# Two-row interleaved layout for x, its masks and factors, with a rebalanced load and scaling schedule across the SP, Activation and Vector queues

A Trainium2 kernel in raw Bass, reviewed for correctness before it was run.

## The reference

~~~python
import numpy as np
import jax
import jax.numpy as jnp
def _softmax(x, axis=-1):
    return jax.nn.softmax(x, axis=axis)
def _gelu(x):
    return jax.nn.gelu(x, approximate=True)
def _silu(x):
    return jax.nn.silu(x)
def _sigmoid(x):
    return jax.nn.sigmoid(x)
def _layernorm(x, axis=-1, eps=1e-5):
    m = jnp.mean(x, axis=axis, keepdims=True)
    v = jnp.var(x, axis=axis, keepdims=True)
    return (x - m) / jnp.sqrt(v + eps)
def _scatter_add(tgt, idx, src, axis=0):
    return tgt.at[idx].add(src)
def _segment_sum(src, seg, n):
    return jax.ops.segment_sum(src, seg, n)
kernel_name = 'mk_adj_resnorm_d1_adj_256_247aac'
def setup_inputs(seed: int = 0):
    np.random.seed(seed)
    _w = jnp.asarray
    def _rec_inputs():
        import jax
        import jax.numpy as jnp
        _gk = jax.random.key(seed)
        x = -0.0005207 + 1.001 * jax.random.normal(jax.random.fold_in(_gk, 1), (8192, 256), jnp.float32)
        _w = (1.0 + jnp.arange(8192, dtype=jnp.float32)) ** -0.5
        _w = _w / _w.mean()
        _pij = jnp.clip(0.00390625 * _w[:, None] * _w[None, :], 0.0, 1.0)
        _a = jax.random.uniform(jax.random.fold_in(_gk, 2), (8192, 8192)) < _pij
        _af = _a.astype(jnp.float32)
        adj = _af
        return x, adj
    x, adj = _rec_inputs()
    def _L0_gnn_setup():
        import jax, jax.numpy as jnp
        import numpy as np
        N = 8192
        IN_DIM = 512
        HID = 256
        REL_DIM = 256
        key = jax.random.key(seed)
        ks = jax.random.split(key, 8)
        s = 1.0 / np.sqrt(IN_DIM)
        return {'relation': jax.random.normal(ks[0], (N, REL_DIM), dtype=jnp.float32), 'context': jax.random.normal(ks[1], (N, IN_DIM), dtype=jnp.float32), 'adj_tensor': jax.random.randint(ks[2], (N, N), 0, 2).astype(jnp.float32), 'W_common': jax.random.normal(ks[3], (HID, IN_DIM), dtype=jnp.float32) * s, 'w_left': jax.random.normal(ks[4], (HID,), dtype=jnp.float32) * (1.0 / np.sqrt(HID)), 'b_left': jax.random.normal(ks[5], (), dtype=jnp.float32) * 0.01, 'w_right': jax.random.normal(ks[6], (HID,), dtype=jnp.float32) * (1.0 / np.sqrt(HID)), 'b_right': jax.random.normal(ks[7], (), dtype=jnp.float32) * 0.01}
    _L0_gnn_all = _L0_gnn_setup()
    _L0_gnn_in = {k: v for k, v in _L0_gnn_all.items() if k in ('context', 'W_common', 'w_left', 'b_left', 'w_right', 'b_right', )}
    del _L0_gnn_all
    return {
        "x": x,
        "adj": adj,
        "L0_gnn_context": _L0_gnn_in["context"],
        "L0_gnn_W_common": _L0_gnn_in["W_common"],
        "L0_gnn_w_left": _L0_gnn_in["w_left"],
        "L0_gnn_b_left": _L0_gnn_in["b_left"],
        "L0_gnn_w_right": _L0_gnn_in["w_right"],
        "L0_gnn_b_right": _L0_gnn_in["b_right"],
    }
def reference(x, adj, L0_gnn_context, L0_gnn_W_common, L0_gnn_w_left, L0_gnn_b_left, L0_gnn_w_right, L0_gnn_b_right):
    import jax
    import jax.numpy as jnp
    def _L0_gnn_ref(relation, context, adj_tensor, W_common, w_left, b_left, w_right, b_right):
        import jax, jax.numpy as jnp
        import numpy as np
        N = 8192
        IN_DIM = 512
        HID = 256
        REL_DIM = 256
        in_fts = context @ W_common.T
        left = in_fts @ w_left + b_left
        right = in_fts @ w_right + b_right
        logits = left[:, None] + right[None, :]
        logits = jnp.where(logits >= 0, logits, 0.2 * logits)
        logits = jnp.where(adj_tensor <= 0.0, -jnp.inf, logits)
        coefs = jax.nn.softmax(logits, axis=-1)
        x = coefs @ relation
        return jax.nn.relu(x)
    x = _layernorm(x + _L0_gnn_ref(x, L0_gnn_context, adj, L0_gnn_W_common, L0_gnn_w_left, L0_gnn_b_left, L0_gnn_w_right, L0_gnn_b_right), axis=-1)
    return x
_drawn_inputs = setup_inputs
def setup_inputs(seed=0):
    import zlib
    import numpy as np
    out = dict(_drawn_inputs(seed))
    spreads = {}
    factors = {}
    for name, (base, spread) in spreads.items():
        noise = np.random.default_rng([zlib.crc32(name.encode()), seed]).standard_normal(out[name].shape)
        drawn = base * np.exp(spread * noise) if base else spread * noise
        out[name] = jnp.asarray(drawn.astype(out[name].dtype))
    for name, factor in factors.items():
        out[name] = (out[name] * factor).astype(out[name].dtype)
    return out
~~~

## The kernel before

This version passed the check below.

~~~python
import math
import concourse.bass as bass
from concourse import mybir
from contextlib import ExitStack
F32 = mybir.dt.float32
F16 = mybir.dt.float16
I32 = mybir.dt.int32
ALU = mybir.AluOpType
ACT = mybir.ActivationFunctionType
AX = mybir.AxisListType
def build(nc, x, adj, ctx_in, w_common, w_left, b_left, w_right, b_right, out):
    N, D = x.shape
    CIN = ctx_in.shape[1]
    HID = w_common.shape[0]
    P = 128
    Q = 4
    B = P // Q
    NQ = N // Q
    JB = NQ // B
    NS = N // B
    SG = P // B
    NG = N // P
    XL = D + 8
    XW = XL
    NB = 4
    NY = 4
    CT = 8
    NCH = JB // CT
    XCH = [(0, 16), (16, 32), (32, 48), (48, 56), (56, 64)]
    NX = len(XCH)
    SW = 8
    LB = 4
    NLB = NG // LB
    LW = LB * SG
    NPL = 12
    NHI = 2
    HB = JB // 2
    WSCALE = 2.0 ** 10
    FSCALE = 2.0 ** 14
    PSCALE = 2.0 ** 15
    KEEP = 2.0 ** 126
    BIG = 2.0 ** 100
    SPREAD = 10.0
    SLOPE = 0.2
    EPS = 1e-5
    FLOOR = -1e28
    GEN = 19
    stack = ExitStack()
    with stack:
        def sb(name, shape, dt=F32):
            return stack.enter_context(nc.sbuf_tensor(name, shape, dt))
        def sem(name):
            return stack.enter_context(nc.semaphore(name))
        X = sb("X", [P, JB, XW])
        T = sb("T", [P, 2, JB, P])
        xs2 = sb("xs2", [P, HB, D])
        strip = sb("strip", [P, NB, NQ])
        gw = sb("gw", [P, NQ])
        arow = sb("arow", [P, NS])
        ident = sb("ident", [P, P])
        ones = sb("ones", [B, P])
        R = sb("R", [P, Q, B])
        r = sb("r", [P, JB])
        E = sb("E", [P, JB + LW])
        Et = sb("Et", [P, JB + LW])
        word = sb("word", [P, JB + LW])
        L = sb("L", [P, LB, SG])
        F = sb("F", [P, JB])
        Fx = sb("Fx", [P, JB])
        SS = sb("SS", [P, JB // SW])
        rT = sb("rT", [P, JB])
        wcol = sb("wcol", [P, 2, HID // P])
        bias = sb("bias", [P, 2])
        small = sb("small", [P, 80])
        y = xs2[:, 0:NY, :]
        xrow = xs2[:, NY:NY + 2, :]
        junk_row = xs2[:, NY + 2, :]
        lctx01 = gw[:, :].rearrange("p (g k) -> p g k", k=CIN)
        lctx = xs2[:, 8:16, :].rearrange("p j d -> p (j d)").rearrange("p (g k) -> p g k", k=CIN)
        ljunk = xs2[:, 16:20, :].rearrange("p j d -> p (j d)").rearrange("p (b k) -> p b k", k=CIN)
        Xflat = X[:, :, :].rearrange("p j w -> p (j w)")
        X16 = Xflat.bitcast(F16).rearrange("p (j w) -> p j w", w=2 * XW)
        T16 = T[:, :, :, :].rearrange("p b j m -> p (b j m)").bitcast(F16).rearrange(
            "p (b j m e) -> p b j m e", b=2, j=JB, e=2)
        word16 = word[:, :].bitcast(F16).rearrange("p (j e) -> p j e", e=2)
        Thalf = [T[:, o, :, :].rearrange("p j m -> p (j m)") for o in range(2)]
        CW = CT * CIN
        ctx_home = [Thalf[1][:, 0:CW], Thalf[1][:, CW:2 * CW], Thalf[0][:, 0:CW], Thalf[0][:, CW:2 * CW]]
        ctx_home += [Xflat[:, c * CW:(c + 1) * CW] for c in range(4)]
        cstage = [home.rearrange("p (t k) -> p t k", k=CIN) for home in ctx_home]
        xs1 = Thalf[1].rearrange("p (j d) -> p j d", d=D)
        W = strip[:, 3, 0:2 * CIN].rearrange("p (h k) -> p h k", h=2)
        wrep = strip[:, 3, 2 * CIN:2 * CIN + 4 * P].rearrange("p (c h m) -> p c h m", c=2, h=2)
        def xrows(j, n=1):
            half = xs2 if j < HB else xs1
            rows = half[:, j % HB:j % HB + n, :]
            return rows if n > 1 else rows.rearrange("p j d -> p (j d)")
        order = list(range(JB - 1, -1, -1))
        when = {j: i for i, j in enumerate(order)}
        mx2, ssx = small[:, 0:2], small[:, 2:3]
        amx = small[:, 4:7]
        cap, flag, zero, warm = (small[:, c:c + 1] for c in range(8, 12))
        pe2, sc = small[:, 14:15], small[:, 15:16]
        half = small[:, 16:17].bitcast(I32)
        power = small[:, 17:18]
        mnq, m1, mn, nmax, c4 = small[:, 18:19], small[:, 19:20], small[:, 20:21], small[:, 21:22], small[:, 22:26]
        nb1, nb2 = small[:, 26:27], small[:, 27:28]
        mxc, diag = small[0:3, 28:29], small[0:3, 29:32]
        c1, c2, bsum = small[:, 64:65], small[:, 65:66], small[:, 74:75]
        l4, S4 = small[:, 66:70], small[:, 70:74]
        lw = slice(JB, JB + LW)
        def st(c, o):
            return small[:, 32 + 8 * o + c:33 + 8 * o + c]
        psum2 = stack.enter_context(nc.psum_tensor("ps", [P, 2, 512], F32))
        ps = [psum2[:, i, :] for i in range(2)]
        pt = stack.enter_context(nc.psum_tensor("pt", [P, 512], F32))
        vl = stack.enter_context(nc.psum_tensor("vl", [P, CIN], F32))
        tab = stack.enter_context(nc.psum_tensor("tab", [P, NQ], F32))
        gw16 = gw[:, :].bitcast(F16)
        s_id = sem("identity_ready")
        s_one = sem("ones_ready")
        s_w = sem("weights_in")
        s_wc = sem("weight_vectors_in")
        s_b = sem("biases_in")
        s_ctx = [sem(f"context_in{s}") for s in range(NCH)]
        s_lc = sem("group_context_in")
        s_const = sem("selectors_ready")
        s_ld = sem("left_dots_done")
        s_lm = sem("left_by_strip_ready")
        s_lb = sem("left_on_all_quadrants")
        s_la = sem("left_read")
        s_lx = sem("left_exponent_ready")
        s_le = sem("left_exponentials_ready")
        s_lw = sem("left_word_steps")
        s_x = [sem(f"x_in{c}") for c in range(NX)]
        s_wrep = sem("w_replicated")
        s_v = sem("v_ready")
        s_dot = sem("dots_done")
        s_lr = sem("right_ready")
        s_stat = sem("r_extremes_by_partition")
        s_bc = sem("maxima_transposed")
        s_dg = sem("maxima_on_diagonal")
        s_all = sem("maxima_on_all_partitions")
        s_amx = sem("maxima_copied")
        s_set = sem("vector_setup_steps")
        s_arg = sem("exponents_ready")
        s_exp = sem("exponentials_ready")
        s_word = sem("word_steps")
        s_gt = sem("general_table_steps")
        s_tab = sem("tables_ready")
        s_ss = sem("x_square_sums")
        s_sc = sem("x_scale_steps")
        s_Fx = sem("x_factors_ready")
        s_xh = sem("x_high_ready")
        s_xl = sem("x_low_ready")
        s_xf = sem("x_scaled_in_place")
        s_xp = sem("x_low_ready_by_pool")
        s_one_col = sem("ones_column_steps")
        s_adj = [sem(f"adj_in{b}") for b in range(NB)]
        s_m = sem("mask_or_exponentials_ready")
        s_p = sem("words_masked")
        s_t = sem("words_transposed")
        s_mm = sem("products_done")
        s_z = sem("general_exponents_ready")
        s_gen = sem("general_steps")
        s_pack = sem("general_pack_steps")
        s_wrel = sem("general_first_exponential")
        s_xr = [sem(f"xrow_in{o}") for o in range(2)]
        s_rd = sem("reciprocal_ready")
        s_y = sem("quotient_ready")
        s_res = sem("residual_ready")
        s_nm = sem("mean_ready")
        s_var = sem("variance_ready")
        s_ve = sem("variance_eps_ready")
        s_rstd = sem("rstd_ready")
        s_nmr = sem("shift_ready")
        s_out = sem("rows_normalised")
        s_store = [sem(f"rows_stored{o}") for o in range(NY)]
        block = stack.enter_context(nc.Block())
        def strip_quarter(queue, n, q):
            queue.dma_start(strip[q * B:(q + 1) * B, n % NB, :],
                            adj[n * B:(n + 1) * B, q * NQ:(q + 1) * NQ]).then_inc(s_adj[n % NB], 16)
        def x_quarter(queue, c, q):
            j0, j1 = XCH[c]
            queue.dma_start(xrows(j0, j1 - j0)[q * B:(q + 1) * B, :, :],
                            x[q * NQ + j0 * B:q * NQ + j1 * B, :].rearrange("(j p) d -> p j d", p=B)).then_inc(s_x[c], 16)
        @block.sync
        def _(sp):
            def load_strip(n):
                for q in (0, 2, 1, 3):
                    strip_quarter(sp, n, q)
            def store(g):
                sp.wait_ge(s_out, g + 1)
                sp.dma_start(out[g * P:(g + 1) * P, :], y[:, g % NY, :]).then_inc(s_store[g % NY], 16)
            def load_xrow(g):
                if g >= 2:
                    sp.wait_ge(s_res, g - 1)
                sp.dma_start(xrow[:, g % 2, :], x[g * P:(g + 1) * P, :]).then_inc(s_xr[g % 2], 16)
            def load_left_rows(b):
                rows = ctx_in[b * LB * P:(b + 1) * LB * P, :].rearrange("(g p) k -> p g k", p=P)
                sp.dma_start(lctx01 if b < 2 else lctx, rows).then_inc(s_lc, 16)
            def load_context(c):
                sp.dma_start(cstage[c], ctx_in.rearrange("(p j) k -> p j k", p=P)[:, c * CT:(c + 1) * CT, :]).then_inc(
                    s_ctx[c], 16)
            sp.dma_start(W, w_common.rearrange("(p h) k -> p h k", p=P)).then_inc(s_w, 16)
            for c, v in enumerate((w_right, w_left)):
                sp.dma_start(wcol[:, c, :], v.rearrange("(p h) -> p h", p=P)).then_inc(s_wc, 16)
            for c in range(2):
                load_context(c)
            load_left_rows(0)
            for c in range(2, NCH):
                load_context(c)
            for c, v in enumerate((b_right, b_left)):
                sp.dma_start(bias[:, c:c + 1], v.broadcast_to([P, 1])).then_inc(s_b, 16)
            sp.wait_ge(s_v, 2)
            for n in range(NB):
                load_strip(n)
            sp.wait_ge(s_dot, 2 * CT)
            for c in range(NX):
                for q in (0, 3) if c < 2 else (0,):
                    x_quarter(sp, c, q)
            sp.wait_ge(s_ld, LB)
            load_left_rows(1)
            for n in range(NS):
                g, k = divmod(n, SG)
                if n + NB < NS:
                    sp.wait_ge(s_t, n + 1)
                    load_strip(n + NB)
                if n == 2 * NB - 1:
                    sp.wait_ge(s_xl, JB - NPL)
                    sp.wait_ge(s_xp, NPL)
                    for h in range(2):
                        load_xrow(h)
                if n % LW == 12 and n // LW + 2 < NLB:
                    b = n // LW + 2
                    sp.wait_ge(s_ld, LB * b)
                    load_left_rows(b)
                if k == 2 and g >= 2:
                    load_xrow(g)
                if k == 2 and g >= 3:
                    store(g - 3)
            for g in range(NG - 3, NG):
                store(g)
            for o in range(NY):
                sp.wait_ge(s_store[o], 16 * (NG // NY))
        @block.gpsimd
        def _(pool):
            nc.gpsimd.memset(ident[:, :], 0.0).then_inc(s_id, 1)
            nc.gpsimd.memset(ones[:, :], 1.0).then_inc(s_one, 1)
            nc.gpsimd.memset(power, -0.5).then_inc(s_one, 1)
            nc.gpsimd.memset(zero, 0.0).then_inc(s_one, 1)
            pool.wait_ge(s_id, 1)
            nc.gpsimd.affine_select(out=ident[:, :], in_=ident[:, :], compare_op=ALU.not_equal, fill=1.0, base=0,
                                    pattern=[[-1, P]], channel_multiplier=1).then_inc(s_id, 1)
            pool.wait_ge(s_Fx, 1)
            pool.wait_ge(s_xl, JB - NPL)
            XB = 4
            for j in range(NPL - XB, -1, -XB):
                rows = xrows(j, XB)
                pool.wait_ge(s_xh, when[j] + 1)
                nc.gpsimd.tensor_tensor(rows, rows,
                                        Fx[:, j:j + XB].rearrange("p (j c) -> p j c", c=1).broadcast_to([P, XB, D]),
                                        ALU.mult).then_inc(s_xf, 1)
                pool.wait_ge(s_xf, (NPL - j) // XB)
                nc.gpsimd.tensor_tensor(X16[:, j:j + XB, XL:XL + D], rows, X16[:, j:j + XB, 0:D],
                                        ALU.subtract).then_inc(s_xp, XB)
            pool.wait_ge(s_one, 2)
            for g in range(NG):
                o = g % NY
                pool.wait_ge(s_var, g + 1)
                nc.gpsimd.tensor_scalar(st(4, o), st(3, o), 1.0 / D, EPS, ALU.mult, ALU.add).then_inc(s_ve, 1)
                pool.wait_ge(s_ve, g + 1)
                nc.gpsimd.tensor_tensor(st(5, o), st(4, o), power, ALU.pow).then_inc(s_rstd, 1)
                pool.wait_ge(s_rstd, g + 1)
                nc.gpsimd.tensor_tensor(st(6, o), st(2, o), st(5, o), ALU.mult).then_inc(s_nmr, 1)
        @block.tensor
        def _(pe):
            pe.wait_ge(s_w, 16)
            pe.wait_ge(s_wrep, 1)
            for c, v in enumerate((ps[0], vl)):
                for h in range(2):
                    m = nc.tensor.matmul(v[:, 0:CIN], wrep[:, c, h, :], W[:, h, :], start=(h == 0), stop=(h == 1))
                m.then_inc(s_v, 1)
            def spread_left(b):
                pe.wait_ge(s_lm, b + 1)
                if b >= 2:
                    pe.wait_ge(s_la, b - 1)
                nc.tensor.matmul(pt[:, 0:LW], R[:, :, :].rearrange("p q i -> p (q i)"),
                                 L[:, :, :].rearrange("p g s -> p (g s)"), start=True, stop=True).then_inc(s_lb, 1)
            pe.wait_ge(s_const, 3)
            spread_left(0)
            pe.wait_ge(s_id, 2)
            pe.wait_ge(s_one, 2)
            pe.wait_ge(s_stat, 2)
            nc.tensor.transpose(pt[0:2, P:2 * P], mx2, ident[:, :]).then_inc(s_bc, 1)
            pe.wait_ge(s_dg, 1)
            nc.tensor.matmul(pt[:, 2 * P:2 * P + 2], ones[0:2, :], diag[0:2, 0:2], start=True, stop=True).then_inc(s_all, 1)
            pe.wait_ge(s_sc, 1)
            nc.tensor.transpose(pt[0:1, P:2 * P], ssx, ident[:, :]).then_inc(s_bc, 1)
            pe.wait_ge(s_dg, 2)
            nc.tensor.matmul(pt[:, 2 * P:2 * P + 1], ones[0:1, :], mxc[0:1, :], start=True, stop=True).then_inc(s_all, 1)
            pe.wait_ge(s_one_col, 2)
            for g in range(NG):
                o = g % 2
                pe.wait_ge(s_t, (g + 1) * SG)
                if g >= 2:
                    pe.wait_ge(s_y, g - 1)
                for i, jb in enumerate(order if g == 0 else range(JB)):
                    hi, lo = T16[:, o, jb, :, 1], T16[:, o, jb, :, 0]
                    if g == 0:
                        pe.wait_ge(s_xh, i + 1)
                    nc.tensor.matmul(ps[o][:, 0:D + 1], hi, X16[:, jb, 0:D + 1], start=(i == 0), stop=False)
                    if g > 0:
                        nc.tensor.matmul(ps[o][:, 0:D + 1], hi, X16[:, jb, XL:XL + D + 1], start=False, stop=False)
                    m = nc.tensor.matmul(ps[o][:, 0:D + 1], lo, X16[:, jb, 0:D + 1], start=False,
                                         stop=(g > 0 and i == JB - 1))
                    if i == JB // 4 and g % LB == 2 and g // LB + 1 < NLB:
                        spread_left(g // LB + 1)
                if g == 0:
                    for i, jb in enumerate(order):
                        if jb < NPL:
                            pe.wait_ge(s_xp, NPL - jb)
                        else:
                            pe.wait_ge(s_xl, when[jb] + 1)
                        m = nc.tensor.matmul(ps[o][:, 0:D + 1], T16[:, o, jb, :, 1], X16[:, jb, XL:XL + D + 1],
                                             start=False, stop=(i == JB - 1))
                m.then_inc(s_mm, 1)
        @block.scalar
        def _(act):
            act.wait_ge(s_one, 3)
            nc.scalar.activation(warm, zero, ACT.Exp)
            act.wait_ge(s_ctx[NCH - 3], 16)
            for c in range(2):
                for q in (1, 2):
                    x_quarter(nc.scalar, c, q)
            act.wait_ge(s_arg, 2)
            nc.scalar.activation(E[:, :], E[:, :], ACT.Exp, scale=1.0 - SLOPE).then_inc(s_exp, 1)
            act.wait_ge(s_arg, 3)
            nc.scalar.activation(F[:, :], F[:, :], ACT.Exp).then_inc(s_exp, 1)
            act.wait_ge(s_set, 2)
            general = act.value_load(flag.bitcast(I32)[0:1, 0:1])
            def rest_of_x(c):
                for q in (1, 2, 3):
                    x_quarter(nc.scalar, c, q)
            def square_sums(c):
                act.wait_ge(s_x[c], 64)
                for j in range(XCH[c][0], XCH[c][1], SW):
                    nc.scalar.activation(Xflat[:, j * XW:j * XW + SW * D], xrows(j, SW).rearrange("p j d -> p (j d)"), ACT.Square,
                                         accum_out=SS[:, j // SW:j // SW + 1]).then_inc(s_ss, 1)
            def high_part(j):
                act.wait_ge(s_Fx, 1)
                nc.scalar.activation(X16[:, j, 0:D], xrows(j), ACT.Copy, scale=Fx[:, j:j + 1]).then_inc(s_xh, 1)
            def left_exponentials(b):
                act.wait_ge(s_lx, b)
                nc.scalar.activation(E[:, lw], E[:, lw], ACT.Exp, scale=1.0 - SLOPE).then_inc(s_le, 1)
            def quotient(g, o, turn):
                act.wait_ge(s_rd, g + 1)
                if not isinstance(turn, int) or turn > 0:
                    act.wait_ge(s_store[o], turn * 16)
                nc.scalar.activation(y[:, o, :], ps[o % 2][:, 0:D], ACT.Relu, scale=st(0, o)).then_inc(s_y, 1)
            def variance(g, o):
                act.wait_ge(s_res, g + 1)
                nc.scalar.activation(st(2, o), st(1, o), ACT.Copy, scale=-1.0 / D).then_inc(s_nm, 1)
                act.wait_ge(s_nm, g + 1)
                if not isinstance(g, int) or g >= 1:
                    act.wait_ge(s_var, g)
                nc.scalar.activation(junk_row, y[:, o, :], ACT.Square, bias=st(2, o),
                                     accum_out=st(3, o)).then_inc(s_var, 1)
            def normalise(g, o):
                act.wait_ge(s_nmr, g + 1)
                nc.scalar.activation(y[:, o, :], y[:, o, :], ACT.Identity, scale=st(5, o),
                                     bias=st(6, o)).then_inc(s_out, 1)
            def keep(n):
                s = strip[:, n % NB, :]
                act.wait_ge(s_adj[n % NB], 64 * (n // NB + 1))
                nc.scalar.activation(s, s, ACT.Relu, scale=KEEP).then_inc(s_m, 1)
            def exponentials(n, b):
                s = strip[:, b, :]
                act.wait_ge(s_z, n + 1)
                nc.scalar.activation(gw[:, :], s, ACT.Exp, bias=nb2, scale=-SLOPE * BIG).then_inc(s_wrel, 1)
                nc.scalar.activation(s, s, ACT.Exp, bias=nb1, scale=-BIG).then_inc(s_m, 1)
            def general_steps(it):
                for u in range(NY):
                    for k in range(SG):
                        late = not isinstance(it, int) or it * NY + u >= 2
                        o, turn = (u + 2) % NY, it - (1 if u < 2 else 0)
                        if late and k == 1:
                            quotient(it * NY + u - 2, o, turn)
                        if late and k == 2:
                            variance(it * NY + u - 2, o)
                        if late and k == 3:
                            normalise(it * NY + u - 2, o)
                        exponentials((it * NY + u) * SG + k, k % NB)
            with act.If(general == 0):
                rest_of_x(2)
                keep(0)
                keep(1)
                rest_of_x(3)
                keep(2)
                keep(3)
                rest_of_x(4)
                for c in range(NX):
                    square_sums(c)
                for n in range(NB, NS):
                    g, k = divmod(n, SG)
                    if k == 3 and g >= 2:
                        quotient(g - 2, (g - 2) % NY, (g - 2) // NY)
                    if k == 0 and g >= 3:
                        variance(g - 3, (g - 3) % NY)
                    if k == 1 and g >= 3:
                        normalise(g - 3, (g - 3) % NY)
                    if n < 2 * NB:
                        for j in order[(n - NB) * 13:(n - NB + 1) * 13]:
                            high_part(j)
                    keep(n)
                    if n == 2 * NB - 1:
                        for j in order[NB * 13:JB]:
                            high_part(j)
                    if n % LW == 0:
                        left_exponentials(n // LW)
                variance(NG - 3, (NG - 3) % NY)
                normalise(NG - 3, (NG - 3) % NY)
            with act.Else():
                for c in range(2, NX):
                    rest_of_x(c)
                for c in range(NX):
                    square_sums(c)
                for j in order:
                    high_part(j)
                general_steps(0)
                general_steps(1)
                with act.Fori(2, NG // NY) as it:
                    general_steps(it)
            for g in range(NG - 2, NG):
                quotient(g, g % NY, g // NY)
                variance(g, g % NY)
                normalise(g, g % NY)
        @block.vector
        def _(dve):
            dve.wait_ge(s_wc, 32)
            for c in range(2):
                for h in range(2):
                    m = nc.vector.tensor_copy(wrep[:, c, h, :], wcol[:, c, h:h + 1].broadcast_to([P, P]))
            m.then_inc(s_wrep, 1)
            dve.wait_ge(s_id, 2)
            nc.vector.tensor_reduce(R[:, 0, :], ident[:, :].rearrange("p (q i) -> p i q", q=Q), AX.X,
                                    ALU.add).then_inc(s_const, 1)
            nc.vector.tensor_reduce(S4, ident[:, :].rearrange("p (q i) -> p q i", q=Q), AX.X, ALU.add).then_inc(s_const, 1)
            dve.wait_ge(s_const, 1)
            nc.vector.tensor_copy(R[:, 1:Q, :], R[:, 0:1, :].broadcast_to([P, Q - 1, B])).then_inc(s_const, 1)
            def left_dot(b, q, rows, junk):
                nc.vector.scalar_tensor_tensor(out=junk, in0=rows[:, q, :], scalar=1.0, in1=vl[:, :], op0=ALU.mult,
                                               op1=ALU.mult, accum_out=l4[:, q:q + 1]).then_inc(s_ld, 1)
            def left_by_strip(b):
                dve.wait_ge(s_ld, b * LB + LB)
                nc.vector.tensor_tensor(L[:, :, :], l4.rearrange("p (g c) -> p g c", c=1).broadcast_to([P, LB, SG]),
                                        S4.rearrange("p (c s) -> p c s", c=1).broadcast_to([P, LB, SG]),
                                        ALU.mult).then_inc(s_lm, 1)
            dve.wait_ge(s_v, 1)
            for c in range(NCH):
                dve.wait_ge(s_ctx[c], 16)
                for t in range(CT):
                    j = c * CT + t
                    if j >= 4:
                        dve.wait_ge(s_dot, j - 3)
                    k = j % 4
                    nc.vector.scalar_tensor_tensor(out=tab[:, k * CIN:(k + 1) * CIN], in0=cstage[c][:, t, :], scalar=1.0,
                                                   in1=ps[0][:, 0:CIN], op0=ALU.mult, op1=ALU.mult,
                                                   accum_out=r[:, j:j + 1]).then_inc(s_dot, 1)
                if c == 2:
                    dve.wait_ge(s_dot, (c + 1) * CT)
                    dve.wait_ge(s_v, 2)
                    dve.wait_ge(s_lc, 16)
                    for q in range(LB):
                        left_dot(0, q, lctx01, tab[:, q * CIN:(q + 1) * CIN])
                    dve.wait_ge(s_const, 3)
                    left_by_strip(0)
            rmax, nrmin = amx[:, 0:1], amx[:, 1:2]
            dve.wait_ge(s_b, 32)
            nc.vector.tensor_tensor(bsum, bias[:, 0:1], bias[:, 1:2], ALU.add).then_inc(s_set, 1)
            dve.wait_ge(s_dot, JB)
            nc.vector.tensor_reduce(mx2[:, 0:1], r[:, :], AX.X, ALU.max).then_inc(s_stat, 1)
            nc.vector.tensor_reduce(mx2[:, 1:2], r[:, :], AX.X, ALU.min, negate=True).then_inc(s_stat, 1)
            nc.vector.transpose(rT[:, :].rearrange("p (c h) -> p h c", h=NHI),
                                r[:, :].rearrange("p (h c) -> p h c", h=NHI)).then_inc(s_lr, 1)
            dve.wait_ge(s_bc, 1)
            nc.vector.tensor_reduce(mxc[0:2, :], pt[0:2, P:2 * P], AX.X, ALU.max).then_inc(s_amx, 1)
            dve.wait_ge(s_amx, 1)
            nc.vector.tensor_scalar(diag[0:2, 0:2], ident[0:2, 0:2], mxc[0:2, :], None, ALU.mult).then_inc(s_dg, 1)
            dve.wait_ge(s_all, 1)
            nc.vector.tensor_copy(amx[:, 0:2], pt[:, 2 * P:2 * P + 2]).then_inc(s_amx, 1)
            dve.wait_ge(s_amx, 2)
            dve.wait_ge(s_set, 1)
            nc.vector.tensor_tensor(c1, bsum, nrmin, ALU.subtract).then_inc(s_amx, 1)
            nc.vector.scalar_tensor_tensor(out=cap, in0=rmax, scalar=-1.0, in1=nrmin, op0=ALU.mult,
                                           op1=ALU.subtract).then_inc(s_amx, 1)
            nc.vector.tensor_scalar(E[:, 0:JB], r[:, :], nrmin, -1.0, ALU.add, ALU.mult).then_inc(s_arg, 1)
            dve.wait_ge(s_amx, 4)
            dve.wait_ge(s_lb, 1)
            nc.vector.tensor_scalar(E[:, lw], pt[:, 0:LW], c1, 0.0, ALU.add, ALU.min).then_inc(s_amx, 1)
            dve.wait_ge(s_amx, 5)
            nc.vector.tensor_scalar(E[:, lw], E[:, lw], cap, None, ALU.max).then_inc(s_arg, 1)
            dve.wait_ge(s_lr, 1)
            nc.vector.tensor_scalar(F[:, :], rT[:, :], rmax, None, ALU.subtract).then_inc(s_arg, 1)
            nc.vector.tensor_scalar(flag.bitcast(I32), cap, -SPREAD, None, ALU.is_lt).then_inc(s_set, 1)
            nc.vector.tensor_tensor(c2, bsum, rmax, ALU.add).then_inc(s_amx, 1)
            dve.wait_ge(s_exp, 1)
            nc.vector.tensor_scalar(Et[:, :].bitcast(I32), E[:, :].bitcast(I32), -8192, None,
                                    ALU.bitwise_and).then_inc(s_word, 1)
            dve.wait_ge(s_word, 1)
            nc.vector.tensor_tensor(E[:, :], E[:, :], Et[:, :], ALU.subtract).then_inc(s_word, 1)
            nc.vector.tensor_scalar(word16[:, :, 1], Et[:, :], WSCALE, None, ALU.mult).then_inc(s_word, 1)
            dve.wait_ge(s_word, 2)
            nc.vector.tensor_scalar(word16[:, :, 0], E[:, :], WSCALE, None, ALU.mult).then_inc(s_word, 1)
            dve.wait_ge(s_word, 4)
            def table():
                nc.vector.transpose(tab[:, :].rearrange("p (c j) -> p j c", c=B),
                                    word[:, 0:JB].rearrange("p (j c) -> p j c", c=1).broadcast_to([P, JB, B])).then_inc(
                    s_tab, 1)
            table()
            nc.vector.tensor_copy(arow[:, 0:LW], word[:, lw]).then_inc(s_tab, 1)
            dve.wait_ge(s_tab, 2)
            dve.wait_ge(s_set, 2)
            dve.wait_ge(s_exp, 2)
            general = dve.value_load(flag.bitcast(I32)[0:1, 0:1])
            def second_left_dots():
                dve.wait_ge(s_lc, 32)
                for q in range(LB):
                    left_dot(1, q, lctx01, Thalf[0][:, q % 2 * CIN:(q % 2 + 1) * CIN])
                    if q < LB - 1:
                        dve.wait_ge(s_ld, LB + q)
                left_by_strip(1)
            def x_factors():
                dve.wait_ge(s_ss, JB // SW)
                nc.vector.tensor_reduce(ssx, SS[:, :], AX.X, ALU.max).then_inc(s_sc, 1)
                nc.vector.tensor_scalar(X16[:, :, D], F[:, :], FSCALE, None, ALU.mult).then_inc(s_one_col, 1)
                dve.wait_ge(s_bc, 2)
                nc.vector.tensor_reduce(mxc[0:1, :], pt[0:1, P:2 * P], AX.X, ALU.max).then_inc(s_dg, 1)
                dve.wait_ge(s_one_col, 1)
                nc.vector.scalar_tensor_tensor(out=X16[:, :, XL + D], in0=F[:, :], scalar=FSCALE, in1=X16[:, :, D],
                                               op0=ALU.mult, op1=ALU.subtract).then_inc(s_one_col, 1)
                dve.wait_ge(s_all, 2)
                nc.vector.tensor_scalar(half, pt[:, 2 * P:2 * P + 1].bitcast(I32), 24, None,
                                        ALU.logical_shift_right).then_inc(s_sc, 1)
                dve.wait_ge(s_sc, 2)
                nc.vector.tensor_scalar(pe2.bitcast(I32), half, 64, None, ALU.add).then_inc(s_sc, 1)
                nc.vector.tensor_scalar(sc.bitcast(I32), half, -1, 204, ALU.mult, ALU.add).then_inc(s_sc, 1)
                dve.wait_ge(s_sc, 3)
                nc.vector.tensor_scalar(pe2.bitcast(I32), pe2.bitcast(I32), 23, None,
                                        ALU.logical_shift_left).then_inc(s_sc, 1)
                dve.wait_ge(s_sc, 4)
                nc.vector.tensor_scalar(sc.bitcast(I32), sc.bitcast(I32), 23, None,
                                        ALU.logical_shift_left).then_inc(s_sc, 1)
                dve.wait_ge(s_sc, 6)
                nc.vector.tensor_scalar(Fx[:, :], F[:, :], sc, None, ALU.mult).then_inc(s_Fx, 1)
            def low_part(j):
                dve.wait_ge(s_xh, when[j] + 1)
                nc.vector.scalar_tensor_tensor(out=X16[:, j, XL:XL + D], in0=xrows(j), scalar=Fx[:, j:j + 1],
                                               in1=X16[:, j, 0:D], op0=ALU.mult, op1=ALU.subtract).then_inc(s_xl, 1)
            def general_tables():
                nc.vector.memset(F[:, :], 1.0).then_inc(s_gt, 1)
                nc.vector.tensor_scalar(word[:, 0:JB], r[:, :], rmax, -1.0 / BIG, ALU.subtract, ALU.mult).then_inc(s_gt, 1)
                dve.wait_ge(s_amx, 6)
                nc.vector.tensor_scalar(arow[:, 0:LW], pt[:, 0:LW], c2, None, ALU.add).then_inc(s_gt, 1)
                dve.wait_ge(s_gt, 3)
                table()
                dve.wait_ge(s_tab, 3)
            def left_step(b, k, fast=True):
                if not fast and isinstance(b, int) and b == 1 and k <= 11:
                    return
                if 7 <= k < 7 + LB:
                    q = k - 7
                    if q == 0:
                        dve.wait_ge(s_lc, (b + 1) * 16)
                    dve.wait_ge(s_ld, b * LB + q - 1)
                    left_dot(b, q, lctx01 if isinstance(b, int) and b == 1 else lctx, ljunk[:, q % 2, :])
                if k == 11:
                    left_by_strip(b)
                if k == 13:
                    dve.wait_ge(s_lb, b + 1)
                    if fast:
                        nc.vector.tensor_scalar(E[:, lw], pt[:, 0:LW], c1, 0.0, ALU.add, ALU.min).then_inc(s_la, 1)
                        dve.wait_ge(s_la, b)
                        nc.vector.tensor_scalar(E[:, lw], E[:, lw], cap, None, ALU.max).then_inc(s_lx, 1)
                    else:
                        a = arow[:, b * LW:(b + 1) * LW] if isinstance(b, int) else arow[:, bass.ds(b * LW, LW)]
                        nc.vector.tensor_scalar(a, pt[:, 0:LW], c2, None, ALU.add).then_inc(s_la, 1)
                if k == 14 and fast:
                    dve.wait_ge(s_le, b)
                    nc.vector.tensor_scalar(Et[:, lw].bitcast(I32), E[:, lw].bitcast(I32), -8192, None,
                                            ALU.bitwise_and).then_inc(s_lw, 1)
                    dve.wait_ge(s_lw, b * 4 - 3)
                    nc.vector.tensor_tensor(E[:, lw], E[:, lw], Et[:, lw], ALU.subtract).then_inc(s_lw, 1)
                    a16 = arow[:, b * LW:(b + 1) * LW].bitcast(F16).rearrange("p (j e) -> p j e", e=2)
                    nc.vector.tensor_scalar(a16[:, :, 1], Et[:, lw], WSCALE, None, ALU.mult).then_inc(s_lw, 1)
                    dve.wait_ge(s_lw, b * 4 - 2)
                    nc.vector.tensor_scalar(a16[:, :, 0], E[:, lw], WSCALE, None, ALU.mult).then_inc(s_lw, 1)
                if k == 15:
                    if fast:
                        dve.wait_ge(s_lw, b * 4)
                    else:
                        dve.wait_ge(s_la, b)
            def masked(n):
                s = strip[:, n % NB, :]
                dve.wait_ge(s_m, n + 1)
                nc.vector.scalar_tensor_tensor(out=s, in0=tab[:, :], scalar=arow[:, n:n + 1], in1=s, op0=ALU.max,
                                               op1=ALU.min).then_inc(s_p, 1)
            def general_weights(n, b, use):
                s = strip[:, b, :]
                s16 = s.bitcast(F16).rearrange("p (c e) -> p c e", e=2)
                hi = gw16[:, 0:NQ]
                an = arow[:, n:n + 1] if isinstance(n, int) else arow[:, bass.ds(n, 1)]
                step = [0]
                def chain(m):
                    m.then_inc(s_gen, 1)
                    step[0] += 1
                    dve.wait_ge(s_gen, n * GEN + step[0])
                dve.wait_ge(s_adj[b], use * 64)
                chain(nc.vector.scalar_tensor_tensor(out=s, in0=s, scalar=0.0, in1=tab[:, :], op0=ALU.is_le,
                                                     op1=ALU.max))
                chain(nc.vector.tensor_reduce(mnq, s, AX.X, ALU.min))
                for q in range(Q):
                    chain(nc.vector.tensor_copy(c4[0:B, q:q + 1], mnq[q * B:(q + 1) * B, :]))
                chain(nc.vector.tensor_reduce(m1[0:B, :], c4[0:B, :], AX.X, ALU.min))
                for q in range(Q):
                    chain(nc.vector.tensor_copy(mn[q * B:(q + 1) * B, :], m1[0:B, :]))
                chain(nc.vector.scalar_tensor_tensor(out=mnq, in0=mn, scalar=-BIG, in1=an, op0=ALU.mult, op1=ALU.add))
                chain(nc.vector.scalar_tensor_tensor(out=mn, in0=mnq, scalar=SLOPE, in1=mnq, op0=ALU.mult, op1=ALU.max))
                chain(nc.vector.tensor_scalar(nmax, mn, FLOOR, -1.0, ALU.max, ALU.mult))
                chain(nc.vector.tensor_tensor(nb1, an, nmax, ALU.add))
                nc.vector.scalar_tensor_tensor(out=nb2, in0=an, scalar=SLOPE, in1=nmax, op0=ALU.mult,
                                               op1=ALU.add).then_inc(s_z, 1)
                dve.wait_ge(s_m, n + 1)
                dve.wait_ge(s_wrel, n + 1)
                chain(nc.vector.tensor_tensor(s, s, gw[:, :], ALU.max))
                chain(nc.vector.tensor_scalar(hi, s, PSCALE, None, ALU.mult))
                chain(nc.vector.scalar_tensor_tensor(out=s, in0=s, scalar=PSCALE, in1=hi, op0=ALU.mult,
                                                     op1=ALU.subtract))
                chain(nc.vector.tensor_copy(s16[:, :, 0], s))
                assert step[0] == GEN
                nc.vector.tensor_copy(s16[:, :, 1], hi).then_inc(s_p, 1)
            def transposed(n, b, g, o, k):
                if k == 0 and (not isinstance(g, int) or g >= 2):
                    dve.wait_ge(s_mm, g - 1)
                dve.wait_ge(s_p, n + 1)
                nc.vector.transpose(T[:, o, :, k * B:(k + 1) * B],
                                    strip[:, b, :].rearrange("p (j i) -> p j i", i=B)).then_inc(s_t, 1)
            def reciprocal(g, o):
                dve.wait_ge(s_mm, g + 1)
                nc.vector.reciprocal(st(0, o), ps[o % 2][:, D:D + 1]).then_inc(s_rd, 1)
            def residual(g, o, turn):
                dve.wait_ge(s_y, g + 1)
                dve.wait_ge(s_xr[o % 2], turn * 16)
                nc.vector.scalar_tensor_tensor(out=y[:, o, :], in0=y[:, o, :], scalar=pe2, in1=xrow[:, o % 2, :],
                                               op0=ALU.mult, op1=ALU.add, accum_out=st(1, o)).then_inc(s_res, 1)
            def finish(g, o, turn, k):
                if k == 0:
                    reciprocal(g, o)
                if k == 1:
                    residual(g, o, turn)
            def general_steps(it, more=True):
                for u in range(NY):
                    g = it * NY + u
                    for k in range(SG):
                        general_weights(g * SG + k, k % NB, it * (NY * SG // NB) + (u * SG + k) // NB + 1)
                        transposed(g * SG + k, k % NB, g, u % 2, k)
                        if not isinstance(it, int) or g >= 2:
                            finish(g - 2, (u + 2) % NY, it * (NY // 2) + u // 2, k)
                        if more:
                            left_step(it + 1, u * SG + k, False)
            with dve.If(general == 0):
                masked(0)
                for n in range(NS):
                    g, k = divmod(n, SG)
                    if n % LW == LW - 1 and n + 1 < NS:
                        left_step(n // LW + 1, n % LW)
                    if n + 1 < NS and not SG - 1 <= n < 2 * SG:
                        masked(n + 1)
                    if n == SG:
                        x_factors()
                        dve.wait_ge(s_Fx, 1)
                        for i in range(SG):
                            for j in order[i * 13:(i + 1) * 13]:
                                low_part(j)
                            masked(n + i)
                        dve.wait_ge(s_xl, JB - NPL)
                    transposed(n, n % NB, g, g % 2, k)
                    if n == 2 * SG - 1:
                        masked(n + 1)
                    if n // LW + 1 < NLB and n % LW < LW - 1:
                        left_step(n // LW + 1, n % LW)
                    if g >= 2:
                        finish(g - 2, (g - 2) % NY, g // 2, k)
            with dve.Else():
                second_left_dots()
                general_tables()
                x_factors()
                dve.wait_ge(s_Fx, 1)
                for j in order[0:JB - NPL]:
                    low_part(j)
                dve.wait_ge(s_xl, JB - NPL)
                general_steps(0)
                general_steps(1)
                with dve.Fori(2, NG // NY - 1) as it:
                    general_steps(it)
                general_steps(NG // NY - 1, more=False)
            for g in range(NG - 2, NG):
                for k in range(2):
                    finish(g, g % NY, g // 2 + 1, k)
_INS = ["x", "adj", "L0_gnn_context", "L0_gnn_W_common", "L0_gnn_w_left", "L0_gnn_b_left", "L0_gnn_w_right",
        "L0_gnn_b_right"]
def kernel(**inputs):
    import numpy as _np
    import concourse.bacc as _bacc
    from concourse import mybir as _mybir
    from concourse.bass_utils import run_bass_kernel_spmd as _run
    nc = _bacc.Bacc("TRN2", target_bir_lowering=False, num_devices=1)
    arrays, args = {}, []
    for name in _INS:
        a = _np.ascontiguousarray(inputs[name])
        if a.ndim == 0:
            a = a.reshape(1)
        arrays[f"in_{name}_dram"] = a
        args.append(nc.dram_tensor(f"in_{name}_dram", a.shape, _mybir.dt.from_np(a.dtype), kind="ExternalInput").ap())
    shape = inputs["x"].shape
    args.append(nc.dram_tensor("out_dram", shape, _mybir.dt.float32, kind="ExternalOutput").ap())
    build(nc, *args)
    r = _run(nc, [arrays], core_ids=[0])
    return r.results[0]["out_dram"]
~~~

## The change

The change makes each x descriptor move two adjacent rows (2 KiB runs instead of 1 KiB) by placing rows `2p` and `2p+1` of every 64-row group on one partition. The mask transposes and the right-hand factors are permuted in the same way, so the products still line up. The x loads are split evenly, with SP issuing quarters 0 and 1 and the scalar queue issuing 2 and 3. The first three chunks leave the scalar queue early, and the high and low fp16 passes run in larger batches to shorten the start-up before the first products.

~~~diff
--- before.py
+++ after.py
@@ -96,8 +96,9 @@
             rows = half[:, j % HB:j % HB + n, :]
             return rows if n > 1 else rows.rearrange("p j d -> p (j d)")
         order = list(range(JB - 1, -1, -1))
         when = {j: i for i, j in enumerate(order)}
+        cut = [0, 44, JB - NPL, JB]
         mx2, ssx = small[:, 0:2], small[:, 2:3]
         amx = small[:, 4:7]
         cap, flag, zero, warm = (small[:, c:c + 1] for c in range(8, 12))
         pe2, sc = small[:, 14:15], small[:, 15:16]
@@ -181,10 +182,10 @@
             queue.dma_start(strip[q * B:(q + 1) * B, n % NB, :],
                             adj[n * B:(n + 1) * B, q * NQ:(q + 1) * NQ]).then_inc(s_adj[n % NB], 16)
         def x_quarter(queue, c, q):
             j0, j1 = XCH[c]
-            queue.dma_start(xrows(j0, j1 - j0)[q * B:(q + 1) * B, :, :],
-                            x[q * NQ + j0 * B:q * NQ + j1 * B, :].rearrange("(j p) d -> p j d", p=B)).then_inc(s_x[c], 16)
+            queue.dma_start(xrows(j0, j1 - j0)[q * B:(q + 1) * B, :, :].rearrange("p (a b) d -> p a (b d)", b=2),
+                            x[q * NQ + j0 * B:q * NQ + j1 * B, :].rearrange("(a p b) d -> p a (b d)", p=B, b=2)).then_inc(s_x[c], 16)
         @block.sync
         def _(sp):
             def load_strip(n):
                 for q in (0, 2, 1, 3):
@@ -216,9 +217,9 @@
             for n in range(NB):
                 load_strip(n)
             sp.wait_ge(s_dot, 2 * CT)
             for c in range(NX):
-                for q in (0, 3) if c < 2 else (0,):
+                for q in (0, 1):
                     x_quarter(sp, c, q)
             sp.wait_ge(s_ld, LB)
             load_left_rows(1)
             for n in range(NS):
@@ -328,20 +329,20 @@
         @block.scalar
         def _(act):
             act.wait_ge(s_one, 3)
             nc.scalar.activation(warm, zero, ACT.Exp)
-            act.wait_ge(s_ctx[NCH - 3], 16)
-            for c in range(2):
-                for q in (1, 2):
+            act.wait_ge(s_ctx[NCH - 2], 16)
+            for c in range(3):
+                for q in (2, 3):
                     x_quarter(nc.scalar, c, q)
             act.wait_ge(s_arg, 2)
             nc.scalar.activation(E[:, :], E[:, :], ACT.Exp, scale=1.0 - SLOPE).then_inc(s_exp, 1)
             act.wait_ge(s_arg, 3)
             nc.scalar.activation(F[:, :], F[:, :], ACT.Exp).then_inc(s_exp, 1)
             act.wait_ge(s_set, 2)
             general = act.value_load(flag.bitcast(I32)[0:1, 0:1])
             def rest_of_x(c):
-                for q in (1, 2, 3):
+                for q in (2, 3):
                     x_quarter(nc.scalar, c, q)
             def square_sums(c):
                 act.wait_ge(s_x[c], 64)
                 for j in range(XCH[c][0], XCH[c][1], SW):
@@ -391,15 +392,12 @@
                         if late and k == 3:
                             normalise(it * NY + u - 2, o)
                         exponentials((it * NY + u) * SG + k, k % NB)
             with act.If(general == 0):
-                rest_of_x(2)
-                keep(0)
-                keep(1)
                 rest_of_x(3)
-                keep(2)
-                keep(3)
                 rest_of_x(4)
+                for n in range(NB):
+                    keep(n)
                 for c in range(NX):
                     square_sums(c)
                 for n in range(NB, NS):
                     g, k = divmod(n, SG)
@@ -408,21 +406,18 @@
                     if k == 0 and g >= 3:
                         variance(g - 3, (g - 3) % NY)
                     if k == 1 and g >= 3:
                         normalise(g - 3, (g - 3) % NY)
-                    if n < 2 * NB:
-                        for j in order[(n - NB) * 13:(n - NB + 1) * 13]:
+                    if n < NB + 3:
+                        for j in order[cut[n - NB]:cut[n - NB + 1]]:
                             high_part(j)
                     keep(n)
-                    if n == 2 * NB - 1:
-                        for j in order[NB * 13:JB]:
-                            high_part(j)
                     if n % LW == 0:
                         left_exponentials(n // LW)
                 variance(NG - 3, (NG - 3) % NY)
                 normalise(NG - 3, (NG - 3) % NY)
             with act.Else():
-                for c in range(2, NX):
+                for c in range(3, NX):
                     rest_of_x(c)
                 for c in range(NX):
                     square_sums(c)
                 for j in order:
@@ -481,9 +476,9 @@
             dve.wait_ge(s_dot, JB)
             nc.vector.tensor_reduce(mx2[:, 0:1], r[:, :], AX.X, ALU.max).then_inc(s_stat, 1)
             nc.vector.tensor_reduce(mx2[:, 1:2], r[:, :], AX.X, ALU.min, negate=True).then_inc(s_stat, 1)
             nc.vector.transpose(rT[:, :].rearrange("p (c h) -> p h c", h=NHI),
-                                r[:, :].rearrange("p (h c) -> p h c", h=NHI)).then_inc(s_lr, 1)
+                                r[:, :].rearrange("p (c h) -> p h c", h=NHI)).then_inc(s_lr, 1)
             dve.wait_ge(s_bc, 1)
             nc.vector.tensor_reduce(mxc[0:2, :], pt[0:2, P:2 * P], AX.X, ALU.max).then_inc(s_amx, 1)
             dve.wait_ge(s_amx, 1)
             nc.vector.tensor_scalar(diag[0:2, 0:2], ident[0:2, 0:2], mxc[0:2, :], None, ALU.mult).then_inc(s_dg, 1)
@@ -642,10 +637,10 @@
             def transposed(n, b, g, o, k):
                 if k == 0 and (not isinstance(g, int) or g >= 2):
                     dve.wait_ge(s_mm, g - 1)
                 dve.wait_ge(s_p, n + 1)
-                nc.vector.transpose(T[:, o, :, k * B:(k + 1) * B],
-                                    strip[:, b, :].rearrange("p (j i) -> p j i", i=B)).then_inc(s_t, 1)
+                nc.vector.transpose(T[:, o, :, k * B:(k + 1) * B].rearrange("p (a e) i -> p a e i", e=2),
+                                    strip[:, b, :].rearrange("p (a i e) -> p a e i", i=B, e=2)).then_inc(s_t, 1)
             def reciprocal(g, o):
                 dve.wait_ge(s_mm, g + 1)
                 nc.vector.reciprocal(st(0, o), ps[o % 2][:, D:D + 1]).then_inc(s_rd, 1)
             def residual(g, o, turn):
@@ -673,20 +668,23 @@
                 for n in range(NS):
                     g, k = divmod(n, SG)
                     if n % LW == LW - 1 and n + 1 < NS:
                         left_step(n // LW + 1, n % LW)
-                    if n + 1 < NS and not SG - 1 <= n < 2 * SG:
+                    if n + 1 < NS and n >= 2 * SG:
+                        masked(n + 1)
+                    if n < SG - 1:
                         masked(n + 1)
                     if n == SG:
                         x_factors()
                         dve.wait_ge(s_Fx, 1)
-                        for i in range(SG):
-                            for j in order[i * 13:(i + 1) * 13]:
-                                low_part(j)
-                            masked(n + i)
+                        for j in order[cut[0]:cut[1]]:
+                            low_part(j)
+                        masked(n)
+                        for j in order[cut[1]:cut[2]]:
+                            low_part(j)
                         dve.wait_ge(s_xl, JB - NPL)
                     transposed(n, n % NB, g, g % 2, k)
-                    if n == 2 * SG - 1:
+                    if SG <= n < 2 * SG:
                         masked(n + 1)
                     if n // LW + 1 < NLB and n % LW < LW - 1:
                         left_step(n // LW + 1, n % LW)
                     if g >= 2:
~~~

## The check

The check is the build for the chip, then a run in the instruction-level simulator with its race detector on. The run must end, and the outputs must be finite and agree with the reference within bounds. The ways it can end:

A. it passes
B. a data race: two accesses to the same memory (SBUF, PSUM or DRAM) that nothing orders, a PSUM bank conflict among them
C. a semaphore race: a wait that different increments can meet, or an increment or clear that is not ordered with a wait and can change what the wait sees
D. deadlock or hang: instructions wait on each other for ever, whether the build finds the cycle, the simulator stops, or the run times out
E. NaN or inf turns up in an output or on the way
F. wrong values: finite, but they differ from the reference by more than the check allows
G. a read of memory that was never written or still holds another tile's data, or an access out of bounds
H. the build refuses the kernel: no space, an operand or instruction that the hardware rules do not allow, or a check of the builder such as low-precision accumulation
I. the chip stops the program with an error

## The review, before the run

**Layout.** `x_quarter` now puts row `q*2048 + 64a + 2p + b` at partition `32q+p`, block `j = 2a+b`. Every `j0` in `XCH` is even, so the pairs do not straddle chunks.
- `transposed` reads strip column `64a + 2i + e` into block `2a+e`, partition `32q+i`. This is the same row.
- `rT[32q+c, 2a+h]` takes `r[32q+a, 2c+h]`, which is row `q*2048 + 64a + 2c + h`. This also agrees.
- `tab` stays in natural column order, as does the strip.
- `ssx` is a maximum over everything, and `xrow` has its own load.

Values are consistent.

**Shapes.** The transpose operands become `[128, 32, 2, 32]`, with three free dimensions. The input steps are 64, 1, 2, and the output's outer pair is regular. Strided transposes already exist in `table()`. The `(b d)` merge is contiguous on both DMA sides. A small refusal risk remains.

**Counts.**
- `s_x[c]`: SP issues q 0 and 1 for all five chunks. Activation issues q 2 and 3 for chunks 0–2 early and 3–4 in either branch. That gives 64 each.
- `masked`: 0–3 by n=2, 4 inside n=4, 5–8 after `transposed(4..7)`, then 9 onward from n=8. Each runs once and in order.
- `cut = [0, 44, 52, 64]` covers all 64 high parts on n=4, 5, 6. DVE takes 52 low parts and Pool takes 12.

**Deadlock.** DVE at n=4 needs 44 high parts, then `keep(4)`. Strip 4 needs only `s_t >= 1`. Low parts 44–51 need Activation's n=5 batch, which precedes `keep(5)`. Strips 5–7 need `s_t` 2–4, all issued by n=3. `x_factors` needs `s_ss = 8`, which follows `keep(0..3)` and waits on nothing later. No cycle was found.

**Reuse of T[1].** `transposed(4)` overwrites `xs1`, but DVE first waits `s_xl >= 52`. That covers j=63..12, so all of `xs1` has been consumed.

**Early loads on the scalar queue: least trust.** The code is now:

`act.wait_ge(s_ctx[NCH - 2], 16)`
`for c in range(3):` … `x_quarter(nc.scalar, c, q)`

Chunks 0 and 1 (j 0–31) land in `xs2`, which has no earlier user. Chunk 2 is j 32–47, and `xrows` sends it to `xs1` rows 0–15. `xs1` is `Thalf[1]`, so these are floats 0–4095 on partitions 64–127.

`ctx_home[0]` is `Thalf[1][:, 0:CW]` with `CW = 4096`, the same bytes. DVE reads them as `cstage[0][:, t, :]` in the first eight right-hand dots.

Nothing orders those reads before the scalar queue's writes. Up to that point Activation has waited only for `s_one` and `s_ctx[6]`. SP issues all eight context loads without waiting on `s_dot`, because each has its own home. The arrival of chunk 6 therefore says nothing about DVE having finished with chunk 0. It is not the completion semaphore of context load 0.

SP protects the same buffer with `sp.wait_ge(s_dot, 2 * CT)`. The old code issued Activation's share of chunk 2 only after `s_set >= 2`, which follows `s_dot >= JB`. The new early loop has no such wait.

In simulated time each context chunk is 2 MiB, roughly 6 µs, so chunk 0 is probably read long before chunk 6 lands. Values would then be right. A detector that follows semaphore order still sees an unordered read and write. The kernel's own style, such as waiting `s_dot, j - 3` before reusing a `tab` slice on the same engine, suggests that order is judged by semaphores and not by luck of timing.

Chunks 3 and 4 on Activation stay behind `s_set >= 2` and are safe.

**Numerics.** Only the summation order changes. The fp16 splits and scales are untouched.

Chances: A 13%, B 76%, C 1%, D 2%, E 1%, F 2%, G 1%, H 4%, I 0%.

Forecast: B.

## The result

The version failed with a data race.

~~~text
RaceCondition: Single-core race (core 0)
WRITE(T) without proper synchronization with prior op READ(T) which is DVE instruction #8, but this WRITE is only synchronized with DVE instructions through #0. The current op is SDMA packets on HWDGE queue of Activation (qActDynamicHW) engines 0,1,2,3,4,5,6,7,8,9,10,11,12,13,14,15 (#4 on engine 0).
Prior Instruction I-16468 : DVE TensorScalarPtr wait:S[context_in0]>=16 out=[dt.float32@tab_set:[[2048, 128], [1, 512]], dt.float32@r_set:[[64, 128], [1, 1]]] in=[dt.float32@T_set+8192:[[16384, 128], [1, 512]], 1, dt.float32@ps_set:[[1024, 128], [1, 512]]] op0=AluOpType.mult reverse0=False op1=AluOpType.mult reverse1=False apply_transpose=False is_tensor_scalar_addr=False is_scalar_tensor_tensor=True is_tensor_tensor_scan=False negate_second_output=False  update:S[dots_done]++1
Current Instruction I-14670 : ACT DMACopy out=[dt.float32@T_set+1056768:[[16384, 32], [512, 8], [1, 512]]] in=[dt.float32@in_x_dram_set+1310720:[[512, 32], [16384, 8], [1, 512]]] queue=qActDynamicHW mode=Copy oob_is_err=True cce_op=AluOpType.bypass single_packet=False ant_dge_precooked=True  update:S[x_in2]+=16
~~~

## The repair

A later version passed the same check. Against the failing version:

~~~diff
--- before.py
+++ after.py
@@ -331,6 +331,7 @@
             act.wait_ge(s_one, 3)
             nc.scalar.activation(warm, zero, ACT.Exp)
             act.wait_ge(s_ctx[NCH - 2], 16)
+            act.wait_ge(s_dot, 2 * CT)
             for c in range(3):
                 for q in (2, 3):
                     x_quarter(nc.scalar, c, q)
~~~

## Why

**The fault.** The early loop on the Activation queue was widened to three chunks, with only these waits ahead of it:

`act.wait_ge(s_one, 3)`
`act.wait_ge(s_ctx[NCH - 2], 16)`
`for c in range(3):`

Chunks 0 and 1 are blocks 0–31 and go to `xs2`. Chunk 2 is blocks 32–47, so `xrows` takes the `xs1` branch. `xs1` is a view of `Thalf[1]`, and rows 0–15 of 256 floats are its floats 0–4095. `ctx_home[0]` is `Thalf[1][:, 0:CW]` with `CW = 8 * 512 = 4096`. These are the same bytes.

**The addresses.**
- `T` has 16384 floats per partition, and its second half starts at 8192. The prior access reads `T_set+8192`, 512 floats on 128 partitions, and waits on `context_in0`. That is `cstage[0][:, 0, :]`, the first right-hand dot.
- The current access writes at 1056768 = 64 × 16384 + 8192, so partition 64, float 8192. It covers 32 partitions and 8 × 512 = 4096 floats on each, and it updates `x_in2`.
- Its source offset is 1310720 = 5120 × 256, and row 5120 is `q*NQ + j0*B` = 4096 + 1024. This is `x_quarter(nc.scalar, 2, 2)`.
- The two overlap on partitions 64–95, floats 8192–8703.

**Why nothing orders them.** `s_one` is raised by Pool. `s_ctx[6]` is raised by a context load that SP issues with no wait on the Vector engine. Activation has therefore learned nothing about Vector progress when it issues the write, which is what "only synchronized with DVE instructions through #0" says. The arrival of chunk 6 in its own home does not show that chunk 0 has been read. Before the change the early loop was `range(2)`. Activation's share of chunk 2 came after `act.wait_ge(s_set, 2)`, which the Vector engine reaches only after `dve.wait_ge(s_dot, JB)`.

By the code, the same gap covers the other seven dots of context chunk 0, and also quarter 3 on partitions 96–127. The message shows one pair only.

**The repair.** The single added line is `act.wait_ge(s_dot, 2 * CT)`. `s_dot` rises once per completed dot and only on the Vector engine. Sixteen increments mean that the dots of context chunks 0 and 1 have finished reading `Thalf[1]`. They also mean that the loads into it have landed, because each chunk's dots follow `dve.wait_ge(s_ctx[c], 16)`. Both the read-before-write and the write-after-write orders now rest on a semaphore. This cures the fault and does not merely quiet the checker. SP already used the same wait before its quarters of x.

The first sixteen dots need context chunks 0 and 1 and `s_v`, and the Vector queue waits for `s_wc`, `s_id` and `s_const` before them; none of these waits on Activation, so the new wait adds no cycle. A threshold of 8 would suffice for chunk 2 by the address arithmetic (not run). Placing the wait only before chunk 2 would keep it off chunks 0 and 1, which would still be held by the context wait (not run).

**What has nothing to do with it.** The two-row layout in `x_quarter`, the strided forms of `transposed` and `rT`, the `cut` batches, the new `masked` order and the SP share of quarters 0 and 1 all stay unchanged in the version that passes. Raising the context wait from `NCH - 3` to `NCH - 2` neither causes nor cures the race.

**Not settled.** The report lists the read as the prior operation of its pair. No run shows whether any dot would read overwritten bytes, because the detector stopped on missing order.

## On a chip

The missing order is real on a chip too, since the engines synchronise only through semaphores and none links these reads to this write: had the Vector engine lagged, x rows would have replaced context on partitions 64–127, giving wrong right-hand dots, with nothing in the kernel to report it. In ordinary timing the seventh context chunk probably lands well after the first has been read, so harm may be rare. This rests on the code and the architecture overview; nothing was run on a chip.

## The review in hindsight

The forecast was right, and the accesses it named (the first eight right-hand dots and the scalar queue's early writes of chunk 2) include the pair that the tool reported. The deciding step was to follow each chunk of the widened loop to its physical home. `xrows` sends block 32 and above to `xs1`, `xs1` is `Thalf[1]`, and `ctx_home[0]` is the first 4096 floats of that half.

The second step was to ask what Activation's two waits prove about the Vector engine. `s_one` comes from Pool, and `s_ctx[6]` comes from a load that SP issues without waiting on `s_dot`, so they prove nothing. The comparison with `sp.wait_ge(s_dot, 2 * CT)`, which guards the same buffer on the other queue, already pointed at the line that the repair adds.

The review also kept the likely timing apart from the order given by semaphores, and so did not let the probable slack of several context loads, at roughly 6 µs each, close the suspicion. The places it called safe (layout, counts, deadlock, reuse of `T[1]` by `transposed(4)`) all stand in the repaired version, which passed.

## What to carry to other kernels

When a DMA is moved earlier or a prefetch loop is given more trips, work out the physical home of every added trip through all its aliased views, and name the earlier readers and writers of those bytes. Then check that the issuing queue itself waits, directly or through a chain of semaphores, for all of those accesses to complete: a wait held by another queue does not by itself order them, and the arrival of a later load in a different home does not by itself show that a compute engine has finished with those bytes. When a load is shared between two queues, check the guard of each queue separately.
